# A change to a kernel

A Trainium2 kernel in raw Bass. Each change is traced through the code before it is run; then its result is given, and at the end why.

## The inputs

From the reference program:

~~~python
kernel_name = 'mk_cond_resid_d1_seqx_r4_ac04f9'
~~~

The reference program's inputs, by name, type and shape:

~~~text
x: float32 [32, 64, 1024]
cond_512: float32 [32, 128]
L0_cond_weights: float32 [4, 64, 64, 3]
L0_cond_biases: float32 [4, 64]
L0_cond_mod_w: float32 [4, 64, 128]
L0_cond_mod_b: float32 [4, 64]
~~~

## The kernel

This version passes the check below. Parts that the changes do not touch are left out, as marked.

~~~python
from contextlib import ExitStack
import concourse.bass as bass
from concourse import mybir
F32 = mybir.dt.float32
F32R = mybir.dt.float32r
ACT = mybir.ActivationFunctionType
ALU = mybir.AluOpType
AX_X = mybir.AxisListType.X
P = 128
PASSES = ((0, 0), (0, 1), (1, 0))
V_S0, V_A0, V_B0, V_E1, V_E2, V_D3, V_C, V_SB1, V_SB2, NVEC = range(10)
def modulated_conv_kernel(nc, x, cond, weights, biases, mod_w, mod_b, out):
    B, C, L = x.shape
    LAYERS, _, _, K = weights.shape
    STYLE = cond.shape[1]
    PAIRS = B // 2
    HALF = L // 2
    SCALE2 = 1.0 / (C * K * K)
    SCALE = float(SCALE2 ** 0.5)
    EPS = 1e-8
    BP = B + 2
    XW = L + 12
    NXS = HALF + 6
    NJ = (HALF + 4) // 2
    NM = HALF - 2
    NR, NA, NH = 5, 4, 7
    EDGE = 3
    ctx = ExitStack()
    with ctx:
        def sb(name, shape, dt=F32):
            return ctx.enter_context(nc.sbuf_tensor(name, shape, dt))
        def ps(name, shape):
            return ctx.enter_context(nc.psum_tensor(name, shape, F32))
        def sem(name):
            return ctx.enter_context(nc.semaphore(name))
        def per_slot(make, name, *a):
            return [make(f"{name}{s}", *a) for s in range(2)]
        ident = sb("ident", [P, P])
        wn = sb("wn", [C, LAYERS, C, K])
        mwn = sb("mwn", [P, 2, STYLE])
        cn = sb("cn", [B, STYLE])
        bn = sb("bn", [LAYERS, 2, C])
        biases2 = sb("biases2", [P, 2, LAYERS])
        mbias, bias = biases2[:, 0], biases2[:, 1]
        mwT = sb("mwT", [P, LAYERS, 2, C])
        cT = sb("cT", [P, B])
        style = sb("style", [P, LAYERS, B])
        style2 = sb("style2", [P, LAYERS, B])
        wsq = sb("wsq", [C, LAYERS, C, K])
        wsum = sb("wsum", [C, LAYERS, C])
        wsumT = sb("wsumT", [C, LAYERS, 2, C])
        dt_ = sb("dt_", [P, LAYERS, B])
        dq = sb("dq", [P, LAYERS, B])
        dr = sb("dr", [P, LAYERS, B])
        da = sb("da", [P, LAYERS, B])
        dm = sb("dm", [P, LAYERS, B])
        vec = sb("vec", [P, NVEC, BP])
# ... lines 58 to 61 left out
        G_mv = sb("G_mv", [P, NA, C])
        w0T = sb("w0T", [P, K, C])
        w0_st = sb("w0_st", [P, 2, P])
        w0_hl = sb("w0_hl", [P, 2, 2, P], F32R)
        y_st = sb("y_st", [C, 6, C])
        z_st = sb("z_st", [P, 3, P])
        o_st = sb("o_st", [P, 3, C])
# ... lines 69 to 76 left out
        xin = [per_slot(sb, f"xin{par}_", [P, XW]) for par in range(2)]
# ... lines 78 to 86 left out
        p_l0 = per_slot(ps, "p_l0", [P, 2, 512])
        p_out = per_slot(ps, "p_out", [P, 512])
        p_R = ps("p_R", [P, 512])
        p_H = ps("p_H", [P, 512])
        zeroed = sem("zeroed")
        ident_made = sem("ident_made")
        w_loaded = sem("w_loaded")
        mw_loaded = sem("mw_loaded")
        cond_loaded = sem("cond_loaded")
        b_loaded = sem("b_loaded")
        e_loaded = sem("e_loaded")
        x_loaded = [per_slot(sem, f"x_loaded{par}_") for par in range(2)]
        put = {n: sem(f"put_{n}") for n in ("styleT", "w0T", "w2T", "wsumT", "style", "demod", "GT", "FT",
                                            "x0e", "ye", "ze", "oe", "zc", "oc")}
        copied = {n: sem(f"copied_{n}") for n in ("styleT", "w0_st", "w0h", "G_mv", "F_st", "rest")}
        made = {n: sem(f"made_{n}") for n in ("wsum", "wsumT", "style2", "blur", "dt", "s0", "vec", "V", "w0l", "y_st",
                                              "zc", "xse", "x0e", "ye", "ze", "yc", "c", "oe")}
        dve_step = sem("dve_step")
        act_step = sem("act_step")
        sqrt_done = sem("sqrt_done")
# ... lines 107 to 125 left out
        def wait(eng, s, value):
            if not isinstance(value, int) or value > 0:
                eng.wait_ge(s, value)
        def col(v, n, lo=0, hi=P):
            return vec[lo:hi, v, bass.ds(n, 1)]
        block = ctx.enter_context(nc.Block())
        @block.gpsimd
        def _(pool):
            for par in range(2):
                for s in range(2):
                    pool.memset(xin[par][s][:, 0:2], 0.0).then_inc(zeroed, 1)
                    pool.memset(xin[par][s][:, L:XW], 0.0).then_inc(zeroed, 1)
            pool.memset(ident[:], 0.0).then_inc(zeroed, 1)
            pool.wait_ge(zeroed, 9)
            pool.affine_select(out=ident[:], in_=ident[:], compare_op=ALU.not_equal, fill=1.0, base=0,
                               pattern=[[-1, P]], channel_multiplier=1).then_inc(ident_made, 1)
            for t in (w0_st, V_st, vec, blur, xe, z_st, x0e, ye, ze):
                pool.memset(t[:], 0.0).then_inc(zeroed, 1)
            count = 18
            for s in range(2):
                for rows, block in ((slice(0, C), NH), (slice(C, P), 0)):
                    pool.wait_ge(zeroed, count)
                    pool.memset(H_st[s][rows, :, block, :].bitcast(F32), 0.0).then_inc(zeroed, 1)
                    count += 1
            pool.wait_ge(zeroed, count)
            pool.wait_ge(made["oe"], 1)
            def put_edges(p):
                for s in range(2):
                    wait(pool, stored[s], 16 * p)
                    n = p * 2 + s
                    pool.tensor_copy(ot[s][:, 0:EDGE], oe[:, bass.ds(n, 1), 0, :].rearrange("c a n -> c (a n)"))\
                        .then_inc(edge_put[s], 1)
                    pool.tensor_copy(ot[s][:, L - EDGE:L], oe[:, bass.ds(n, 1), 1, :].rearrange("c a n -> c (a n)"))\
                        .then_inc(edge_put[s], 1)
            put_edges(0)
            with pool.Fori(1, PAIRS) as p:
                put_edges(p)
        @block.sync
        def _(sp):
            sp.dma_start(wn[:], weights.rearrange("l o i k -> o l i k")).then_inc(w_loaded, 16)
            sp.dma_start(mwn[:], mod_w.rearrange("(t l) c s -> (l c) t s", t=2)).then_inc(mw_loaded, 16)
            sp.dma_start(cn[:], cond).then_inc(cond_loaded, 16)
            def load(s, p, par):
                n = p * 2 + s
                wait(sp, xl_made[s], p - 1)
                wait(sp, xr_made[s], p - 1)
                src = x[bass.ds(n, 1), :, :].rearrange("a c l -> (a c) l")
                sp.dma_start(xin[par][s][0:C, 2:2 + L], src).then_inc(x_loaded[par][s], 16)
                sp.dma_start(xin[par][s][C:P, 1:1 + L], src).then_inc(x_loaded[par][s], 16)
            def place_H(p):
                wait(sp, Hl_made, p + 1)
                wait(sp, main_done[1], p)
                sp.dma_start(H_st[1][0:C, :, 0:NH, :].bitcast(F32), H_hl[C:P].bitcast(F32)).then_inc(H_placed[1], 16)
                sp.dma_start(H_st[1][C:P, :, 1:NH + 1, :].bitcast(F32), H_hl[C:P].bitcast(F32)).then_inc(H_placed[1], 16)
            def store(s, p):
                n = p * 2 + s
                wait(sp, out_made[s], 2 * (p + 1))
                wait(sp, edge_put[s], 2 * (p + 1))
                dst = out[bass.ds(n, 1), :, :].rearrange("a c l -> (a c) l")
                sp.dma_start(dst, ot[s][:]).then_inc(stored[s], 16)
            sp.wait_ge(zeroed, 8)
            load(0, 0, 0)
            sp.dma_start(bn[:, 0, :], mod_b).then_inc(b_loaded, 16)
            sp.dma_start(bn[:, 1, :], biases).then_inc(b_loaded, 16)
            load(1, 0, 0)
            load(0, 1, 1)
            load(1, 1, 1)
            sp.wait_ge(zeroed, 14)
            sp.dma_start(xe[:, 0, :, 1:8], x[:, :, 0:7].rearrange("b c n -> c b n")).then_inc(e_loaded, 16)
            sp.dma_start(xe[:, 1, :, 0:7], x[:, :, L - 7:L].rearrange("b c n -> c b n")).then_inc(e_loaded, 16)
            place_H(0)
            def turn(p, par):
                load(0, p + 2, par)
                store(0, p)
                load(1, p + 2, par)
                place_H(p + 1)
                store(1, p)
            turn(0, 0)
            turn(1, 1)
            with sp.Fori(1, PAIRS // 2 - 1) as i:
                turn(i * 2, 0)
                turn(i * 2 + 1, 1)
            p = PAIRS - 2
            store(0, p)
            place_H(p + 1)
            store(1, p)
            for s in range(2):
                store(s, PAIRS - 1)
            for s in range(2):
                sp.wait_ge(stored[s], 16 * PAIRS)
        @block.tensor
        def _(pe):
            pe.wait_ge(ident_made, 1)
            pe.wait_ge(w_loaded, 16)
            def transpose_taps(bank, l):
                for k in range(K):
                    for h in range(2):
                        ins = pe.matmul(bank[h * C:(h + 1) * C, k * C:(k + 1) * C], wn[:, l, :, k],
                                        ident[0:C, 0:C], start=True, stop=True)
                return ins
            transpose_taps(p_out[0], 0).then_inc(put["w0T"], 1)
            pe.wait_ge(mw_loaded, 16)
            pe.wait_ge(cond_loaded, 16)
            for t in range(2):
                pe.transpose(p_l0[0][:, 0, t * P:(t + 1) * P], mwn[:, t, :], ident[:])
            pe.transpose(p_l0[0][:, 0, 2 * P:2 * P + B], cn[:], ident[0:B, 0:B]).then_inc(put["styleT"], 1)
            pe.wait_ge(made["wsum"], 1)
            for l in range(LAYERS):
                ins = pe.transpose(p_l0[1][0:C, 0, l * C:(l + 1) * C], wsum[:, l, :], ident[0:C, 0:C])
            ins.then_inc(put["wsumT"], 1)
            pe.wait_ge(b_loaded, 32)
            for j in range(2):
                b0 = LAYERS * B + j * LAYERS
                for h in range(2):
                    pe.matmul(p_l0[0][h * C:(h + 1) * C, 1, b0:b0 + LAYERS], bn[:, j, :], ident[0:LAYERS, 0:LAYERS],
                              start=True, stop=True)
            pe.wait_ge(copied["styleT"], 1)
            for l in range(LAYERS):
                ins = pe.matmul(p_l0[0][:, 1, l * B:(l + 1) * B], mwT[:, l].rearrange("p a c -> p (a c)"), cT[:],
                                start=True, stop=True)
            ins.then_inc(put["style"], 1)
            pe.wait_ge(made["blur"], 1)
            for m in range(NA):
                k0 = (NA - 1 - m) * C
                pe.transpose(p_out[1][:, k0:k0 + C], blur[:, 1, 2 * m:2 * m + 2, :].rearrange("p t i -> p (t i)"),
                             ident[0:C, 0:C])
            for m in range(3):
                k0 = (NA + m) * C
                ins = pe.transpose(p_out[1][:, k0:k0 + C],
                                   blur[:, 1, 2 * m + 1:2 * m + 3, :].rearrange("p t i -> p (t i)"),
                                   ident[0:C, 0:C])
            ins.then_inc(put["GT"], 1)
            pe.wait_ge(made["wsumT"], 1)
            pe.wait_ge(made["style2"], 1)
            for l in range(LAYERS):
                ins = pe.matmul(p_l0[1][:, 1, l * B:(l + 1) * B], wsumT[:, l].rearrange("p a c -> p (a c)"),
                                style2[0:C, l, :], start=True, stop=True)
            ins.then_inc(put["demod"], 1)
            for m in range(3):
                ins = pe.transpose(p_R[:, m * C:(m + 1) * C],
                                   blur[:, 0, 2 * m + 1:2 * m + 3, :].rearrange("p t i -> p (t i)"),
                                   ident[0:C, 0:C])
            ins.then_inc(put["FT"], 1)
            transpose_taps(p_H, 2).then_inc(put["w2T"], 1)
            def compose_R(s, p):
                wait(pe, Al_made[s], p + 1)
                if s == 0:
                    wait(pe, R_evac[1], p)
                else:
                    wait(pe, R_evac[0], p + 1)
                for q, (a, b) in enumerate(PASSES):
                    for st in range(2):
                        ins = pe.matmul(p_R[:, st * C:(st + NA) * C], V_hl[:, a, st, :],
                                        A_sb[s][:, b].rearrange("p a c -> p (a c)"),
                                        start=(q == 0 and st == 0), stop=(q == 2 and st == 1),
                                        skip_group_check=True)
                ins.then_inc(R_done[s], 1)
            def compose_H(p):
                wait(pe, Hl_made, p)
                wait(pe, R_evac[0], p + 1)
                wait(pe, R_evac[1], p + 1)
                for c in range(3):
                    for s in range(2):
                        ins = pe.matmul(p_H[s * C:(s + 1) * C, c * C:(c + NR) * C], F_st[:, c, :],
                                        R_sb[s][:].rearrange("p a c -> p (a c)"), start=(c == 0), stop=(c == 2),
                                        skip_group_check=True)
                ins.then_inc(H_done, 1)
            def layer0(s, p):
                wait(pe, xl_made[s], p + 1)
                wait(pe, x0_evac[s], p)
                for bank in range(2):
                    for q, (a, b) in enumerate(PASSES):
                        for st in range(2):
                            e0 = bank * NJ + st
                            ins = pe.matmul(p_l0[s][:, bank, 0:NJ], w0_hl[:, a, st, :], xs[s][:, b, e0:e0 + NJ],
                                            start=(q == 0 and st == 0), stop=(q == 2 and st == 1))
                ins.then_inc(l0_done[s], 1)
            def main(s, p):
                if s == 0:
                    wait(pe, H_placed[0], 2 * (p + 1))
                else:
                    wait(pe, H_placed[1], 32 * (p + 1))
                wait(pe, x0l_made[s], p + 1)
                wait(pe, out_made[s], 2 * p)
                for q, (a, b) in enumerate(PASSES):
                    for t in range(4):
                        blk = NH - 1 - 2 * t
                        ins = pe.matmul(p_out[s][:, 0:NM],
                                        H_st[s][:, a, blk:blk + 2, :].rearrange("p a c -> p (a c)"),
                                        x0[s][:, b, t:t + NM], start=(q == 0 and t == 0), stop=(q == 2 and t == 3))
                ins.then_inc(main_done[s], 1)
            pe.wait_ge(made["w0l"], 1)
            pe.wait_ge(made["style2"], 1)
            pe.wait_ge(copied["styleT"], 1)
            layer0(0, 0)
            pe.wait_ge(made["V"], 1)
            pe.wait_ge(copied["F_st"], 1)
            compose_R(0, 0)
            pe.wait_ge(made["dt"], 1)
            layer0(1, 0)
            compose_R(1, 0)
            pe.wait_ge(copied["rest"], 1)
            pe.wait_ge(made["yc"], 1)
            for k in range(3):
                ins = pe.matmul(p_out[1][:, 0:B], z_st[:, k, :], yc[:], start=(k == 0), stop=(k == 2))
            ins.then_inc(put["zc"], 1)
            compose_H(0)
            pe.wait_ge(made["zc"], 1)
            for k in range(3):
                ins = pe.matmul(p_out[1][0:C, 0:B], o_st[:, k, :], zc[:], start=(k == 0), stop=(k == 2))
            ins.then_inc(put["oc"], 1)
            pe.wait_ge(zeroed, 22)
            p_e = p_l0[1][:, 0]
            def edge_x0():
                pe.wait_ge(made["xse"], 1)
                pe.wait_ge(x0_evac[1], 1)
                for k in range(K):
                    ins = pe.matmul(p_e[0:C, 0:2 * B * 6], w0T[0:C, k, :], xse[:, :, :, k:k + 6],
                                    start=(k == 0), stop=(k == K - 1))
                ins.then_inc(put["x0e"], 1)
            def edge_y():
                pe.wait_ge(made["x0e"], 1)
                for k in range(K):
                    c = 4 - 2 * k
                    ins = pe.matmul(p_e[:, 0:2 * B * 5], y_st[:, c:c + 2, :].rearrange("p a c -> p (a c)"),
                                    x0e[:, :, :, k:k + 5], start=(k == 0), stop=(k == K - 1))
                ins.then_inc(put["ye"], 1)
            def edge_z():
                pe.wait_ge(made["ye"], 1)
                for k in range(3):
                    ins = pe.matmul(p_e[:, 0:2 * B * 4], z_st[:, k, :], ye[:, :, :, k:k + 4],
                                    start=(k == 0), stop=(k == 2))
                ins.then_inc(put["ze"], 1)
            def edge_out():
                pe.wait_ge(made["ze"], 1)
                for k in range(3):
                    ins = pe.matmul(p_e[0:C, 0:2 * B * EDGE], o_st[:, k, :], ze[:, :, :, k:k + EDGE],
                                    start=(k == 0), stop=(k == 2))
                ins.then_inc(put["oe"], 1)
            def turn(p):
                compose_R(0, p + 1)
                main(0, p)
                compose_R(1, p + 1)
                layer0(0, p + 1)
                compose_H(p + 1)
                main(1, p)
                layer0(1, p + 1)
            compose_R(0, 1)
            edge_x0()
            main(0, 0)
            edge_y()
            compose_R(1, 1)
            layer0(0, 1)
            edge_z()
            compose_H(1)
            pe.wait_ge(made["c"], 1)
            main(1, 0)
            edge_out()
            pe.wait_ge(made["oe"], 1)
            layer0(1, 1)
            with pe.Fori(1, PAIRS - 1) as p:
# ... lines 387 to 390 left out
        def _(act):
            def copy(o, a, signal=act_step):
                act.activation(o, a, ACT.Copy).then_inc(signal, 1)
            act.wait_ge(zeroed, 10)
            act.wait_ge(put["w0T"], 1)
            wT = p_out[0][:, 0:3 * C].rearrange("p (k c) -> p k c", c=C)
            copy(w0_st[0:C, 0, 0:C], wT[0:C, 0])
            copy(w0_st[C:P, 0, 0:C], wT[C:P, 1])
            copy(w0_st[C:P, 0, C:P], wT[C:P, 0])
            copy(w0_st[0:C, 1, 0:C], wT[0:C, 2])
            copy(w0_st[0:C, 1, C:P], wT[0:C, 1])
            copy(w0_st[C:P, 1, C:P], wT[C:P, 2], copied["w0_st"])
            act.wait_ge(put["styleT"], 1)
            copy(cT[:], p_l0[0][:, 0, 2 * P:2 * P + B])
            for h in range(2):
                copy(mwT[:, :, h, :], p_l0[0][:, 0, 0:2 * P].rearrange("p (l c) -> p l c", c=C),
                     copied["styleT"] if h else act_step)
            act.wait_ge(copied["w0_st"], 1)
            copy(w0_hl[:, 0], w0_st[:], copied["w0h"])
            act.wait_ge(put["GT"], 1)
            act.activation(G_mv[:], p_out[1][:, 0:NA * C].rearrange("p (a c) -> p a c", c=C), ACT.Copy,
                           scale=0.125).then_inc(copied["G_mv"], 1)
            def split_x(s, p, par, use):
                wait(act, x_loaded[par][s], 32 * (use + 1))
                wait(act, l0_done[s], p)
                act.activation(xs[s][:, 0, 0:NXS - 1], xin[par][s][:, 0:2 * NXS - 2:2], ACT.Copy,
                               scale=col(V_S0, p * 2 + s)).then_inc(xh_made[s], 1)
            def make_A(s, p):
                wait(act, R_done[s], p)
                act.activation(A_sb[s][:, 0], G_mv[:], ACT.Copy, scale=col(V_E2, p * 2 + s)).then_inc(Ah_made[s], 1)
            def evac_R(s, p):
                wait(act, R_done[s], p + 1)
                wait(act, H_done, p)
                act.activation(R_sb[s][:].rearrange("p a c -> p (a c)"), p_R[:, 0:NR * C], ACT.Copy,
                               scale=col(V_E1, p * 2 + s)).then_inc(R_evac[s], 1)
            def evac_x0(s, p):
                wait(act, l0_done[s], p + 1)
                wait(act, x0l_made[s], p)
                n = p * 2 + s
                act.activation(x0f[s][:], p_l0[s][:, :, 0:NJ], ACT.Identity, scale=col(V_A0, n),
                               bias=col(V_B0, n)).then_inc(x0_evac[s], 1)
            def evac_H(p):
                wait(act, H_done, p + 1)
                wait(act, H_placed[0], 2 * p)
                wait(act, H_placed[1], 32 * p)
                act.activation(H_hl[:, 0], p_H[:, 0:NH * C].rearrange("p (a c) -> p a c", c=C), ACT.Copy)\
                   .then_inc(Hh_made, 1)
            def residual(s, p, par):
                wait(act, out_made[s], 2 * (p - 1))
                act.activation(xr[par][s][:], xin[par][s][0:C, 2:2 + L], ACT.Identity, bias=col(V_C, p * 2 + s, 0, C))\
                   .then_inc(xr_made[s], 1)
            act.wait_ge(made["s0"], 1)
            split_x(0, 0, 0, 0)
            act.wait_ge(made["dt"], 1)
            act.activation(dq[:], dt_[:], ACT.Sqrt).then_inc(sqrt_done, 1)
            split_x(1, 0, 0, 0)
            act.wait_ge(put["FT"], 1)
            act.activation(F_st[:], p_R[:, 0:3 * C].rearrange("p (a c) -> p a c", c=C), ACT.Copy,
                           scale=0.25).then_inc(copied["F_st"], 1)
            act.wait_ge(made["vec"], 1)
            act.wait_ge(copied["G_mv"], 1)
            make_A(0, 0)
            make_A(1, 0)
            evac_x0(0, 0)
            evac_R(0, 0)
            make_A(0, 1)
            evac_R(1, 0)
            make_A(1, 1)
            act.wait_ge(zeroed, 15)
            act.wait_ge(put["w2T"], 1)
            act.activation(o_st[:], p_out[1][:, NA * C:(NA + 3) * C].rearrange("p (a c) -> p a c", c=C), ACT.Copy,
                           scale=0.125).then_inc(act_step, 1)
            copy(w0T[:], wT)
            w2T = p_H[:, 0:3 * C].rearrange("p (k c) -> p k c", c=C)
            copy(z_st[C:P, 0, 0:C], w2T[C:P, 0])
            copy(z_st[0:C, 1, 0:C], w2T[0:C, 1])
            copy(z_st[0:C, 1, C:P], w2T[0:C, 0])
            copy(z_st[C:P, 1, 0:C], w2T[C:P, 2])
            copy(z_st[C:P, 1, C:P], w2T[C:P, 1])
            copy(z_st[0:C, 2, C:P], w2T[0:C, 2], copied["rest"])
            evac_x0(1, 0)
            evac_H(0)
            act.wait_ge(made["c"], 1)
            residual(0, 0, 0)
            residual(1, 0, 0)
            def turn(p, par, use):
                split_x(0, p + 1, 1 - par, use)
                evac_R(0, p + 1)
                make_A(0, p + 2)
                split_x(1, p + 1, 1 - par, use)
                residual(0, p + 1, 1 - par)
                evac_R(1, p + 1)
                make_A(1, p + 2)
                residual(1, p + 1, 1 - par)
                evac_x0(0, p + 1)
                evac_H(p + 1)
                evac_x0(1, p + 1)
            turn(0, 0, 0)
            with act.Fori(0, PAIRS // 2 - 1) as i:
                turn(i * 2 + 1, 1, i + 1)
                turn(i * 2 + 2, 0, i + 1)
        @block.vector
        def _(dve):
            n_step = [0]
            def step(ins, name=None):
                if name:
                    ins.then_inc(made[name], 1)
                    last[0] = (made[name], 1)
                else:
                    n_step[0] += 1
                    ins.then_inc(dve_step, 1)
                    last[0] = (dve_step, n_step[0])
            last = [None]
            def then():
                dve.wait_ge(*last[0])
            def tt(o, a, b, op, name=None):
                step(dve.tensor_tensor(o, a, b, op), name)
            def ts(o, a, s1, s2=None, op0=ALU.mult, op1=ALU.bypass, name=None):
                if s2 is None:
                    step(dve.tensor_scalar(o, a, s1, None, op0), name)
                else:
                    step(dve.tensor_scalar(o, a, s1, s2, op0, op1), name)
            def stt(o, a, s1, b, op0, op1, name=None):
                step(dve.scalar_tensor_tensor(out=o, in0=a, scalar=s1, in1=b, op0=op0, op1=op1), name)
            dve.wait_ge(w_loaded, 16)
            tt(wsq[:], wn[:], wn[:], ALU.mult)
            then()
            step(dve.tensor_reduce(wsum[:], wsq[:], AX_X, ALU.add), "wsum")
            dve.wait_ge(zeroed, 13)
            w = [wn[:, 1:4:2, :, k] for k in range(K)]
            u = [blur[:, :, c + 1, :] for c in range(6)]
            stt(u[1], w[0], 3.0, w[1], ALU.mult, ALU.add)
# ... lines 523 to 528 left out
            then()
            tt(u[2], u[2], w[2], ALU.add)
            tt(u[3], u[3], w[0], ALU.add, "blur")
            dve.wait_ge(put["wsumT"], 1)
            for h in range(2):
                ts(wsumT[:, :, h, :], p_l0[1][0:C, 0, 0:LAYERS * C].rearrange("p (l c) -> p l c", c=C), 1.0,
                   name="wsumT" if h else None)
            dve.wait_ge(put["style"], 1)
            ts(biases2[:].rearrange("p j l -> p (j l)"), p_l0[0][:, 1, LAYERS * B:LAYERS * (B + 2)], 1.0)
            then()
            tt(style[:], p_l0[0][:, 1, 0:LAYERS * B].rearrange("p (l b) -> p l b", b=B),
               mbias.unsqueeze(2).to_broadcast([P, LAYERS, B]), ALU.add)
            then()
            tt(style2[:], style[:], style[:], ALU.mult, "style2")
            dve.wait_ge(zeroed, 12)
            ts(vec[:, V_S0, 0:B], style[:, 0, :], 1.0, name="s0")
            ts(vec[:, V_B0, 0:B], style[:, 1, :], 1.0)
            tt(vec[:, V_E1, 0:B], style[:, 2, :], style[:, 1, :], ALU.mult)
            ts(vec[:, V_SB1, 0:B], style[:, 2, :], bias[:, 1:2])
            ts(vec[:, V_SB2, 0:B], style[:, 3, :], bias[:, 2:3])
            dve.wait_ge(put["demod"], 1)
            ts(dt_[:], p_l0[1][:, 1, 0:LAYERS * B].rearrange("p (l b) -> p l b", b=B), SCALE2, EPS,
               ALU.mult, ALU.add, "dt")
            dve.wait_ge(copied["w0h"], 1)
            tt(w0_hl[:, 1], w0_st[:], w0_hl[:, 0].bitcast(F32), ALU.subtract, "w0l")
            dve.wait_ge(sqrt_done, 1)
            step(dve.reciprocal(dr[:], dq[:]))
            def make_A(s, p):
                wait(dve, Ah_made[s], p + 1)
                dve.scalar_tensor_tensor(out=A_sb[s][:, 1], in0=G_mv[:], scalar=col(V_E2, p * 2 + s),
                                         in1=A_sb[s][:, 0].bitcast(F32), op0=ALU.mult, op1=ALU.subtract)\
                    .then_inc(Al_made[s], 1)
            def split_x(s, p, par):
                wait(dve, xh_made[s], p + 1)
                dve.scalar_tensor_tensor(out=xs[s][:, 1, 0:NXS - 1], in0=xin[par][s][:, 0:2 * NXS - 2:2],
                                         scalar=col(V_S0, p * 2 + s), in1=xs[s][:, 0, 0:NXS - 1].bitcast(F32),
                                         op0=ALU.mult, op1=ALU.subtract).then_inc(xl_made[s], 1)
            def split_x0(s, p):
                wait(dve, x0_evac[s], p + 1)
                wait(dve, main_done[s], p)
                src = x0f[s][:].rearrange("p a j -> p (a j)")
                dve.tensor_copy(x0[s][:, 0, :], src).then_inc(x0h_made[s], 1)
                dve.wait_ge(x0h_made[s], p + 1)
                dve.tensor_tensor(x0[s][:, 1, :], src, x0[s][:, 0, :].bitcast(F32), ALU.subtract)\
                    .then_inc(x0l_made[s], 1)
            def evac_H(p):
                wait(dve, Hh_made, p + 1)
                dve.tensor_tensor(H_hl[:, 1], p_H[:, 0:NH * C].rearrange("p (a c) -> p a c", c=C),
                                  H_hl[:, 0].bitcast(F32), ALU.subtract).then_inc(Hl_made, 1)
                dve.wait_ge(Hl_made, p + 1)
                wait(dve, main_done[0], p)
                for h in range(2):
                    dve.tensor_copy(H_st[0][h * C:(h + 1) * C, :, h:h + NH, :], H_hl[0:C].bitcast(F32))\
                       .then_inc(H_placed[0], 1)
            def finish(s, p, par):
                wait(dve, main_done[s], p + 1)
                wait(dve, xr_made[s], p + 1)
                wait(dve, stored[s], 16 * p)
                n = p * 2 + s
                k = NM - 1
                for h, (m0, c0) in enumerate(((1, EDGE + 1), (0, EDGE))):
                    cols = slice(c0, c0 + 2 * k - 1, 2)
                    dve.scalar_tensor_tensor(out=ot[s][:, cols], in0=p_out[s][h * C:(h + 1) * C, m0:m0 + k],
                                             scalar=col(V_D3, n, h * C, (h + 1) * C), in1=xr[par][s][:, cols],
                                             op0=ALU.mult, op1=ALU.add).then_inc(out_made[s], 1)
            split_x(0, 0, 0)
            then()
            tt(da[:], dr[:], dr[:], ALU.mult)
            then()
            tt(da[:], da[:], dt_[:], ALU.mult)
# ... lines 599 to 601 left out
            tt(dm[:], dr[:], da[:], ALU.mult)
            then()
            tt(vec[:, V_E2, 0:B], style[:, 3, :], dm[:, 2, :], ALU.mult)
            tt(vec[:, V_A0, 0:B], dm[:, 1, :], dm[:, 0, :], ALU.mult)
            ts(vec[:, V_B0, 0:B], dm[:, 1, :], bias[:, 0:1])
            ts(vec[:, V_D3, 0:B], dm[:, 3, :], 1.0, name="vec")
            V = [wn[:, 2, :, K - 1 - b] for b in range(K)]
            ts(V_st[0:C, 0, 0:C], V[0], 1.0)
            ts(V_st[C:P, 0, 0:C], V[1], 1.0)
# ... lines 611 to 616 left out
            then()
            tt(V_hl[:, 1], V_st[:], V_hl[:, 0].bitcast(F32), ALU.subtract, "V")
            make_A(0, 0)
            split_x(1, 0, 0)
            make_A(1, 0)
            ts(yc[:], vec[:, V_SB1, 0:B], 2.0, name="yc")
            ts(y_st[:], blur[:, 0, 1:7, :], 0.25, name="y_st")
            split_x0(0, 0)
            make_A(0, 1)
            make_A(1, 1)
            def bc(v, rows, width):
                return vec[rows, v, 0:B].unsqueeze(2).to_broadcast([rows.stop - rows.start, B, width])
            lo, all_ = slice(0, C), slice(0, P)
            dve.wait_ge(put["zc"], 1)
            tt(zc[:], p_out[1][:, 0:B], vec[:, V_E2, 0:B], ALU.mult)
            then()
            tt(zc[:], zc[:], vec[:, V_SB2, 0:B], ALU.add, "zc")
            split_x0(1, 0)
            evac_H(0)
            dve.wait_ge(put["oc"], 1)
            tt(vec[0:C, V_C, 0:B], p_out[1][0:C, 0:B], vec[0:C, V_D3, 0:B], ALU.mult)
            then()
            ts(vec[0:C, V_C, 0:B], vec[0:C, V_C, 0:B], bias[0:C, 3:4], op0=ALU.add, name="c")
            dve.wait_ge(zeroed, 18)
            dve.wait_ge(e_loaded, 32)
            for side in range(2):
                tt(xse[:, side], xe[:, side], bc(V_S0, lo, 8), ALU.mult, "xse" if side else None)
            def edge(dst, src, rows, width, scale, offset, name, times=1.0):
                d = [dst[:, side, :, 1 - side:1 - side + width] for side in range(2)]
                for side in range(2):
                    a = src[rows, side * B * width:(side + 1) * B * width].rearrange("p (b n) -> p b n", n=width)
                    tt(d[side], a, bc(scale, rows, width), ALU.mult)
                then()
                for side in range(2):
                    stt(d[side], bc(offset, rows, width), times, d[side], ALU.mult, ALU.add,
                        name if side and name else None)
            p_e = p_l0[1][:, 0]
            def edge_x0():
                dve.wait_ge(put["x0e"], 1)
                edge(x0e, p_e, lo, 6, V_A0, V_B0, "x0e")
            def edge_y():
                dve.wait_ge(put["ye"], 1)
                edge(ye, p_e, all_, 5, V_E1, V_SB1, None, 2.0)
                then()
                stt(ye[0:C, 0, :, 1], vec[0:C, V_SB1, 0:B], -0.25, ye[0:C, 0, :, 1], ALU.mult, ALU.add)
                stt(ye[C:P, 1, :, 4], vec[C:P, V_SB1, 0:B], -0.25, ye[C:P, 1, :, 4], ALU.mult, ALU.add, "ye")
            def edge_z():
                dve.wait_ge(put["ze"], 1)
                edge(ze, p_e, all_, 4, V_E2, V_SB2, "ze")
            def edge_out():
                dve.wait_ge(put["oe"], 1)
                for op in range(3):
                    for side in range(2):
                        d = oe[:, :, side, :]
                        if op == 0:
                            a = p_e[0:C, side * B * EDGE:(side + 1) * B * EDGE]
                            tt(d, a.rearrange("p (b n) -> p b n", n=EDGE), bc(V_D3, lo, EDGE), ALU.mult)
                        elif op == 1:
                            ts(d, d, bias[0:C, 3:4], op0=ALU.add)
                        else:
                            first = 4 if side else 1
                            tt(d, d, xe[:, side, :, first:first + EDGE], ALU.add, "oe" if side else None)
                    if op < 2:
                        then()
            def turn(p, par):
                split_x(0, p + 1, 1 - par)
                make_A(0, p + 2)
                split_x(1, p + 1, 1 - par)
                finish(0, p, par)
                make_A(1, p + 2)
                split_x0(0, p + 1)
                evac_H(p + 1)
                finish(1, p, par)
                split_x0(1, p + 1)
            split_x(0, 1, 1)
            split_x(1, 1, 1)
            edge_x0()
            make_A(0, 2)
            finish(0, 0, 0)
            edge_y()
            make_A(1, 2)
            split_x0(0, 1)
            edge_z()
            evac_H(1)
            finish(1, 0, 0)
            edge_out()
            split_x0(1, 1)
# ... lines 704 to 708 left out
_INS = ["x", "cond_512", "L0_cond_weights", "L0_cond_biases", "L0_cond_mod_w", "L0_cond_mod_b"]
def kernel(**inputs):
# ... lines 711 to 716 left out
    for name in _INS:
        a = _np.ascontiguousarray(inputs[name])
        arrays[f"in_{name}_dram"] = a
        args.append(nc.dram_tensor(f"in_{name}_dram", a.shape, _mybir.dt.from_np(a.dtype), kind="ExternalInput").ap())
    shape = inputs["x"].shape
    args.append(nc.dram_tensor("out_0_dram", shape, _mybir.dt.float32, kind="ExternalOutput").ap())
# ... lines 723 to 726 left out
~~~

## The check

Each version is built for the chip and then run in the instruction-level simulator with its race detector on. The run must end, and the outputs must be finite and agree with the reference within bounds. A version can fail by a data race, a semaphore race, a deadlock, NaN or inf, wrong values, a read of memory that it has not written, or a refusal by the build. The simulator fills memory that was never written with NaN and refuses most reads of bytes that still belong to an earlier tile.

## Change 1, to the kernel above

~~~diff
--- before.py
+++ after.py
@@ -62,6 +62,7 @@
         G_mv = sb("G_mv", [P, NA, C])
         w0T = sb("w0T", [P, K, C])
         w0_st = sb("w0_st", [P, 2, P])
+        sqrt_warm = sb("sqrt_warm", [P, 2])
         w0_hl = sb("w0_hl", [P, 2, 2, P], F32R)
         y_st = sb("y_st", [C, 6, C])
         z_st = sb("z_st", [P, 3, P])
@@ -96,7 +97,7 @@
         b_loaded = sem("b_loaded")
         e_loaded = sem("e_loaded")
         x_loaded = [per_slot(sem, f"x_loaded{par}_") for par in range(2)]
-        put = {n: sem(f"put_{n}") for n in ("styleT", "w0T", "w2T", "wsumT", "style", "demod", "GT", "FT",
+        put = {n: sem(f"put_{n}") for n in ("styleT", "w02T", "wsumT", "style", "demod", "GT", "FT",
                                             "x0e", "ye", "ze", "oe", "zc", "oc")}
         copied = {n: sem(f"copied_{n}") for n in ("styleT", "w0_st", "w0h", "G_mv", "F_st", "rest")}
         made = {n: sem(f"made_{n}") for n in ("wsum", "wsumT", "style2", "blur", "dt", "s0", "vec", "V", "w0l", "y_st",
@@ -131,6 +132,9 @@
         block = ctx.enter_context(nc.Block())
         @block.gpsimd
         def _(pool):
+            pool.dma_start(cn[:], cond).then_inc(cond_loaded, 16)
+            pool.dma_start(bn[:, 0, :], mod_b).then_inc(b_loaded, 16)
+            pool.dma_start(bn[:, 1, :], biases).then_inc(b_loaded, 16)
             for par in range(2):
                 for s in range(2):
                     pool.memset(xin[par][s][:, 0:2], 0.0).then_inc(zeroed, 1)
@@ -162,9 +166,8 @@
                 put_edges(p)
         @block.sync
         def _(sp):
+            sp.dma_start(mwn[:], mod_w.rearrange("(t l) c s -> (l c) t s", t=2)).then_inc(mw_loaded, 16)
             sp.dma_start(wn[:], weights.rearrange("l o i k -> o l i k")).then_inc(w_loaded, 16)
-            sp.dma_start(mwn[:], mod_w.rearrange("(t l) c s -> (l c) t s", t=2)).then_inc(mw_loaded, 16)
-            sp.dma_start(cn[:], cond).then_inc(cond_loaded, 16)
             def load(s, p, par):
                 n = p * 2 + s
                 wait(sp, xl_made[s], p - 1)
@@ -185,8 +188,6 @@
                 sp.dma_start(dst, ot[s][:]).then_inc(stored[s], 16)
             sp.wait_ge(zeroed, 8)
             load(0, 0, 0)
-            sp.dma_start(bn[:, 0, :], mod_b).then_inc(b_loaded, 16)
-            sp.dma_start(bn[:, 1, :], biases).then_inc(b_loaded, 16)
             load(1, 0, 0)
             load(0, 1, 1)
             load(1, 1, 1)
@@ -216,23 +217,11 @@
         @block.tensor
         def _(pe):
             pe.wait_ge(ident_made, 1)
-            pe.wait_ge(w_loaded, 16)
-            def transpose_taps(bank, l):
-                for k in range(K):
-                    for h in range(2):
-                        ins = pe.matmul(bank[h * C:(h + 1) * C, k * C:(k + 1) * C], wn[:, l, :, k],
-                                        ident[0:C, 0:C], start=True, stop=True)
-                return ins
-            transpose_taps(p_out[0], 0).then_inc(put["w0T"], 1)
             pe.wait_ge(mw_loaded, 16)
             pe.wait_ge(cond_loaded, 16)
             for t in range(2):
                 pe.transpose(p_l0[0][:, 0, t * P:(t + 1) * P], mwn[:, t, :], ident[:])
             pe.transpose(p_l0[0][:, 0, 2 * P:2 * P + B], cn[:], ident[0:B, 0:B]).then_inc(put["styleT"], 1)
-            pe.wait_ge(made["wsum"], 1)
-            for l in range(LAYERS):
-                ins = pe.transpose(p_l0[1][0:C, 0, l * C:(l + 1) * C], wsum[:, l, :], ident[0:C, 0:C])
-            ins.then_inc(put["wsumT"], 1)
             pe.wait_ge(b_loaded, 32)
             for j in range(2):
                 b0 = LAYERS * B + j * LAYERS
@@ -244,6 +233,24 @@
                 ins = pe.matmul(p_l0[0][:, 1, l * B:(l + 1) * B], mwT[:, l].rearrange("p a c -> p (a c)"), cT[:],
                                 start=True, stop=True)
             ins.then_inc(put["style"], 1)
+            pe.wait_ge(w_loaded, 16)
+            for l in (0, 2):
+                for k in range(K):
+                    c0 = (l // 2 * K + k) * C
+                    for h in range(2):
+                        ins = pe.matmul(p_out[0][h * C:(h + 1) * C, c0:c0 + C], wn[:, l, :, k], ident[0:C, 0:C],
+                                        start=True, stop=True)
+            ins.then_inc(put["w02T"], 1)
+            pe.wait_ge(made["wsum"], 1)
+            for l in range(LAYERS):
+                ins = pe.transpose(p_l0[1][0:C, 0, l * C:(l + 1) * C], wsum[:, l, :], ident[0:C, 0:C])
+            ins.then_inc(put["wsumT"], 1)
+            pe.wait_ge(made["wsumT"], 1)
+            pe.wait_ge(made["style2"], 1)
+            for l in range(LAYERS):
+                ins = pe.matmul(p_l0[1][:, 1, l * B:(l + 1) * B], wsumT[:, l].rearrange("p a c -> p (a c)"),
+                                style2[0:C, l, :], start=True, stop=True)
+            ins.then_inc(put["demod"], 1)
             pe.wait_ge(made["blur"], 1)
             for m in range(NA):
                 k0 = (NA - 1 - m) * C
@@ -255,18 +262,11 @@
                                    blur[:, 1, 2 * m + 1:2 * m + 3, :].rearrange("p t i -> p (t i)"),
                                    ident[0:C, 0:C])
             ins.then_inc(put["GT"], 1)
-            pe.wait_ge(made["wsumT"], 1)
-            pe.wait_ge(made["style2"], 1)
-            for l in range(LAYERS):
-                ins = pe.matmul(p_l0[1][:, 1, l * B:(l + 1) * B], wsumT[:, l].rearrange("p a c -> p (a c)"),
-                                style2[0:C, l, :], start=True, stop=True)
-            ins.then_inc(put["demod"], 1)
             for m in range(3):
                 ins = pe.transpose(p_R[:, m * C:(m + 1) * C],
                                    blur[:, 0, 2 * m + 1:2 * m + 3, :].rearrange("p t i -> p (t i)"),
                                    ident[0:C, 0:C])
             ins.then_inc(put["FT"], 1)
-            transpose_taps(p_H, 2).then_inc(put["w2T"], 1)
             def compose_R(s, p):
                 wait(pe, Al_made[s], p + 1)
                 if s == 0:
@@ -318,22 +318,24 @@
             pe.wait_ge(made["style2"], 1)
             pe.wait_ge(copied["styleT"], 1)
             layer0(0, 0)
+            pe.wait_ge(made["dt"], 1)
+            layer0(1, 0)
             pe.wait_ge(made["V"], 1)
             pe.wait_ge(copied["F_st"], 1)
             compose_R(0, 0)
-            pe.wait_ge(made["dt"], 1)
-            layer0(1, 0)
             compose_R(1, 0)
+            compose_H(0)
             pe.wait_ge(copied["rest"], 1)
             pe.wait_ge(made["yc"], 1)
             for k in range(3):
                 ins = pe.matmul(p_out[1][:, 0:B], z_st[:, k, :], yc[:], start=(k == 0), stop=(k == 2))
             ins.then_inc(put["zc"], 1)
-            compose_H(0)
+            compose_R(0, 1)
             pe.wait_ge(made["zc"], 1)
             for k in range(3):
                 ins = pe.matmul(p_out[1][0:C, 0:B], o_st[:, k, :], zc[:], start=(k == 0), stop=(k == 2))
             ins.then_inc(put["oc"], 1)
+            layer0(0, 1)
             pe.wait_ge(zeroed, 22)
             p_e = p_l0[1][:, 0]
             def edge_x0():
@@ -370,14 +372,12 @@
                 compose_H(p + 1)
                 main(1, p)
                 layer0(1, p + 1)
-            compose_R(0, 1)
+            main(0, 0)
             edge_x0()
-            main(0, 0)
+            compose_R(1, 1)
             edge_y()
-            compose_R(1, 1)
-            layer0(0, 1)
+            compose_H(1)
             edge_z()
-            compose_H(1)
             pe.wait_ge(made["c"], 1)
             main(1, 0)
             edge_out()
@@ -391,8 +391,15 @@
         def _(act):
             def copy(o, a, signal=act_step):
                 act.activation(o, a, ACT.Copy).then_inc(signal, 1)
+            act.wait_ge(zeroed, 1)
+            act.activation(sqrt_warm[:], xin[0][0][:, 0:2], ACT.Sqrt, bias=1.0)
+            act.wait_ge(put["styleT"], 1)
+            copy(cT[:], p_l0[0][:, 0, 2 * P:2 * P + B])
+            for h in range(2):
+                copy(mwT[:, :, h, :], p_l0[0][:, 0, 0:2 * P].rearrange("p (l c) -> p l c", c=C),
+                     copied["styleT"] if h else act_step)
             act.wait_ge(zeroed, 10)
-            act.wait_ge(put["w0T"], 1)
+            act.wait_ge(put["w02T"], 1)
             wT = p_out[0][:, 0:3 * C].rearrange("p (k c) -> p k c", c=C)
             copy(w0_st[0:C, 0, 0:C], wT[0:C, 0])
             copy(w0_st[C:P, 0, 0:C], wT[C:P, 1])
@@ -400,16 +407,8 @@
             copy(w0_st[0:C, 1, 0:C], wT[0:C, 2])
             copy(w0_st[0:C, 1, C:P], wT[0:C, 1])
             copy(w0_st[C:P, 1, C:P], wT[C:P, 2], copied["w0_st"])
-            act.wait_ge(put["styleT"], 1)
-            copy(cT[:], p_l0[0][:, 0, 2 * P:2 * P + B])
-            for h in range(2):
-                copy(mwT[:, :, h, :], p_l0[0][:, 0, 0:2 * P].rearrange("p (l c) -> p l c", c=C),
-                     copied["styleT"] if h else act_step)
             act.wait_ge(copied["w0_st"], 1)
             copy(w0_hl[:, 0], w0_st[:], copied["w0h"])
-            act.wait_ge(put["GT"], 1)
-            act.activation(G_mv[:], p_out[1][:, 0:NA * C].rearrange("p (a c) -> p a c", c=C), ACT.Copy,
-                           scale=0.125).then_inc(copied["G_mv"], 1)
             def split_x(s, p, par, use):
                 wait(act, x_loaded[par][s], 32 * (use + 1))
                 wait(act, l0_done[s], p)
@@ -444,6 +443,9 @@
             act.wait_ge(made["dt"], 1)
             act.activation(dq[:], dt_[:], ACT.Sqrt).then_inc(sqrt_done, 1)
             split_x(1, 0, 0, 0)
+            act.wait_ge(put["GT"], 1)
+            act.activation(G_mv[:], p_out[1][:, 0:NA * C].rearrange("p (a c) -> p a c", c=C), ACT.Copy,
+                           scale=0.125).then_inc(copied["G_mv"], 1)
             act.wait_ge(put["FT"], 1)
             act.activation(F_st[:], p_R[:, 0:3 * C].rearrange("p (a c) -> p a c", c=C), ACT.Copy,
                            scale=0.25).then_inc(copied["F_st"], 1)
@@ -454,38 +456,47 @@
             evac_x0(0, 0)
             evac_R(0, 0)
             make_A(0, 1)
+            evac_x0(1, 0)
             evac_R(1, 0)
             make_A(1, 1)
             act.wait_ge(zeroed, 15)
-            act.wait_ge(put["w2T"], 1)
             act.activation(o_st[:], p_out[1][:, NA * C:(NA + 3) * C].rearrange("p (a c) -> p a c", c=C), ACT.Copy,
                            scale=0.125).then_inc(act_step, 1)
             copy(w0T[:], wT)
-            w2T = p_H[:, 0:3 * C].rearrange("p (k c) -> p k c", c=C)
+            w2T = p_out[0][:, 3 * C:6 * C].rearrange("p (k c) -> p k c", c=C)
             copy(z_st[C:P, 0, 0:C], w2T[C:P, 0])
             copy(z_st[0:C, 1, 0:C], w2T[0:C, 1])
             copy(z_st[0:C, 1, C:P], w2T[0:C, 0])
             copy(z_st[C:P, 1, 0:C], w2T[C:P, 2])
             copy(z_st[C:P, 1, C:P], w2T[C:P, 1])
             copy(z_st[0:C, 2, C:P], w2T[0:C, 2], copied["rest"])
-            evac_x0(1, 0)
+            split_x(0, 1, 1, 0)
             evac_H(0)
+            evac_R(0, 1)
+            make_A(0, 2)
+            evac_x0(0, 1)
+            split_x(1, 1, 1, 0)
             act.wait_ge(made["c"], 1)
             residual(0, 0, 0)
             residual(1, 0, 0)
+            evac_R(1, 1)
+            make_A(1, 2)
+            evac_H(1)
+            residual(0, 1, 1)
+            residual(1, 1, 1)
+            evac_x0(1, 1)
             def turn(p, par, use):
                 split_x(0, p + 1, 1 - par, use)
                 evac_R(0, p + 1)
                 make_A(0, p + 2)
                 split_x(1, p + 1, 1 - par, use)
-                residual(0, p + 1, 1 - par)
                 evac_R(1, p + 1)
                 make_A(1, p + 2)
+                evac_x0(0, p + 1)
+                residual(0, p + 1, 1 - par)
+                evac_H(p + 1)
                 residual(1, p + 1, 1 - par)
-                evac_x0(0, p + 1)
-                evac_H(p + 1)
                 evac_x0(1, p + 1)
-            turn(0, 0, 0)
             with act.Fori(0, PAIRS // 2 - 1) as i:
                 turn(i * 2 + 1, 1, i + 1)
                 turn(i * 2 + 2, 0, i + 1)
@@ -516,6 +527,19 @@
             tt(wsq[:], wn[:], wn[:], ALU.mult)
             then()
             step(dve.tensor_reduce(wsum[:], wsq[:], AX_X, ALU.add), "wsum")
+            dve.wait_ge(put["style"], 1)
+            dve.wait_ge(zeroed, 12)
+            ts(biases2[:].rearrange("p j l -> p (j l)"), p_l0[0][:, 1, LAYERS * B:LAYERS * (B + 2)], 1.0)
+            then()
+            tt(style[:], p_l0[0][:, 1, 0:LAYERS * B].rearrange("p (l b) -> p l b", b=B),
+               mbias.unsqueeze(2).to_broadcast([P, LAYERS, B]), ALU.add)
+            then()
+            ts(vec[:, V_S0, 0:B], style[:, 0, :], 1.0, name="s0")
+            tt(style2[:], style[:], style[:], ALU.mult, "style2")
+            dve.wait_ge(put["wsumT"], 1)
+            for h in range(2):
+                ts(wsumT[:, :, h, :], p_l0[1][0:C, 0, 0:LAYERS * C].rearrange("p (l c) -> p l c", c=C), 1.0,
+                   name="wsumT" if h else None)
             dve.wait_ge(zeroed, 13)
             w = [wn[:, 1:4:2, :, k] for k in range(K)]
             u = [blur[:, :, c + 1, :] for c in range(6)]
@@ -529,30 +553,9 @@
             then()
             tt(u[2], u[2], w[2], ALU.add)
             tt(u[3], u[3], w[0], ALU.add, "blur")
-            dve.wait_ge(put["wsumT"], 1)
-            for h in range(2):
-                ts(wsumT[:, :, h, :], p_l0[1][0:C, 0, 0:LAYERS * C].rearrange("p (l c) -> p l c", c=C), 1.0,
-                   name="wsumT" if h else None)
-            dve.wait_ge(put["style"], 1)
-            ts(biases2[:].rearrange("p j l -> p (j l)"), p_l0[0][:, 1, LAYERS * B:LAYERS * (B + 2)], 1.0)
-            then()
-            tt(style[:], p_l0[0][:, 1, 0:LAYERS * B].rearrange("p (l b) -> p l b", b=B),
-               mbias.unsqueeze(2).to_broadcast([P, LAYERS, B]), ALU.add)
-            then()
-            tt(style2[:], style[:], style[:], ALU.mult, "style2")
-            dve.wait_ge(zeroed, 12)
-            ts(vec[:, V_S0, 0:B], style[:, 0, :], 1.0, name="s0")
-            ts(vec[:, V_B0, 0:B], style[:, 1, :], 1.0)
-            tt(vec[:, V_E1, 0:B], style[:, 2, :], style[:, 1, :], ALU.mult)
-            ts(vec[:, V_SB1, 0:B], style[:, 2, :], bias[:, 1:2])
-            ts(vec[:, V_SB2, 0:B], style[:, 3, :], bias[:, 2:3])
             dve.wait_ge(put["demod"], 1)
             ts(dt_[:], p_l0[1][:, 1, 0:LAYERS * B].rearrange("p (l b) -> p l b", b=B), SCALE2, EPS,
                ALU.mult, ALU.add, "dt")
-            dve.wait_ge(copied["w0h"], 1)
-            tt(w0_hl[:, 1], w0_st[:], w0_hl[:, 0].bitcast(F32), ALU.subtract, "w0l")
-            dve.wait_ge(sqrt_done, 1)
-            step(dve.reciprocal(dr[:], dq[:]))
             def make_A(s, p):
                 wait(dve, Ah_made[s], p + 1)
                 dve.scalar_tensor_tensor(out=A_sb[s][:, 1], in0=G_mv[:], scalar=col(V_E2, p * 2 + s),
@@ -591,7 +594,11 @@
                     dve.scalar_tensor_tensor(out=ot[s][:, cols], in0=p_out[s][h * C:(h + 1) * C, m0:m0 + k],
                                              scalar=col(V_D3, n, h * C, (h + 1) * C), in1=xr[par][s][:, cols],
                                              op0=ALU.mult, op1=ALU.add).then_inc(out_made[s], 1)
+            dve.wait_ge(copied["w0h"], 1)
+            tt(w0_hl[:, 1], w0_st[:], w0_hl[:, 0].bitcast(F32), ALU.subtract, "w0l")
             split_x(0, 0, 0)
+            dve.wait_ge(sqrt_done, 1)
+            step(dve.reciprocal(dr[:], dq[:]))
             then()
             tt(da[:], dr[:], dr[:], ALU.mult)
             then()
@@ -602,9 +609,10 @@
             tt(dm[:], dr[:], da[:], ALU.mult)
             then()
             tt(vec[:, V_E2, 0:B], style[:, 3, :], dm[:, 2, :], ALU.mult)
+            tt(vec[:, V_E1, 0:B], style[:, 2, :], style[:, 1, :], ALU.mult)
             tt(vec[:, V_A0, 0:B], dm[:, 1, :], dm[:, 0, :], ALU.mult)
-            ts(vec[:, V_B0, 0:B], dm[:, 1, :], bias[:, 0:1])
-            ts(vec[:, V_D3, 0:B], dm[:, 3, :], 1.0, name="vec")
+            ts(vec[:, V_B0, 0:B], dm[:, 1, :], bias[:, 0:1], name="vec")
+            split_x(1, 0, 0)
             V = [wn[:, 2, :, K - 1 - b] for b in range(K)]
             ts(V_st[0:C, 0, 0:C], V[0], 1.0)
             ts(V_st[C:P, 0, 0:C], V[1], 1.0)
@@ -617,22 +625,26 @@
             then()
             tt(V_hl[:, 1], V_st[:], V_hl[:, 0].bitcast(F32), ALU.subtract, "V")
             make_A(0, 0)
-            split_x(1, 0, 0)
             make_A(1, 0)
+            ts(vec[:, V_D3, 0:B], dm[:, 3, :], 1.0)
+            ts(vec[:, V_SB1, 0:B], style[:, 2, :], bias[:, 1:2])
+            ts(vec[:, V_SB2, 0:B], style[:, 3, :], bias[:, 2:3])
+            then()
             ts(yc[:], vec[:, V_SB1, 0:B], 2.0, name="yc")
             ts(y_st[:], blur[:, 0, 1:7, :], 0.25, name="y_st")
             split_x0(0, 0)
             make_A(0, 1)
+            split_x0(1, 0)
             make_A(1, 1)
             def bc(v, rows, width):
                 return vec[rows, v, 0:B].unsqueeze(2).to_broadcast([rows.stop - rows.start, B, width])
             lo, all_ = slice(0, C), slice(0, P)
+            evac_H(0)
             dve.wait_ge(put["zc"], 1)
             tt(zc[:], p_out[1][:, 0:B], vec[:, V_E2, 0:B], ALU.mult)
             then()
             tt(zc[:], zc[:], vec[:, V_SB2, 0:B], ALU.add, "zc")
-            split_x0(1, 0)
-            evac_H(0)
+            split_x(0, 1, 1)
             dve.wait_ge(put["oc"], 1)
             tt(vec[0:C, V_C, 0:B], p_out[1][0:C, 0:B], vec[0:C, V_D3, 0:B], ALU.mult)
             then()
@@ -688,16 +700,15 @@
                 evac_H(p + 1)
                 finish(1, p, par)
                 split_x0(1, p + 1)
-            split_x(0, 1, 1)
+            make_A(0, 2)
             split_x(1, 1, 1)
+            finish(0, 0, 0)
             edge_x0()
-            make_A(0, 2)
-            finish(0, 0, 0)
+            split_x0(0, 1)
             edge_y()
             make_A(1, 2)
-            split_x0(0, 1)
+            evac_H(1)
             edge_z()
-            evac_H(1)
             finish(1, 0, 0)
             edge_out()
             split_x0(1, 1)
~~~

### Trace

1. Diff inventory.
- SBUF: new `sqrt_warm` [P, 2], 8 bytes per partition.
- Semaphores: `put["w0T"]` and `put["w2T"]` become `put["w02T"]`.
- Pool: the DMAs of `cn` and `bn` (`cond_loaded`, `b_loaded`) move here, ahead of the memsets.
- SP: `mwn` before `wn`; the `cn` and `bn` DMAs go.
- PE preamble: styleT, biases, style, then taps 0 and 2 into `p_out[0]`, then wsumT, demod, GT, FT.
- PE start-up: `layer0(1, 0)`, `compose_H(0)`, `compose_R(0, 1)`, `layer0(0, 1)` and the edge stages move.
- ACT: a warm-up Sqrt reads `xin[0][0][:, 0:2]`; the styleT copies come first; G_mv is later; `turn(0, 0, 0)` is written out; the order in `turn` changes.
- DVE: style before blur; `vec` columns, w0l, reciprocal and split moved; start-up reordered.

2. Names. `w02T` is incremented once by the last tap matmul and awaited by ACT with `act.wait_ge(put["w02T"], 1)`. No printed line still uses `w0T` or `w2T` as a `put` key. `w2T = p_out[0][:, 3 * C:6 * C]` matches `c0 = (l // 2 * K + k) * C` with K = 3: l = 2 starts at 3C = 192 and ends at 384, inside the 512 columns of one bank.

3. Warm-up Sqrt. The lines are `act.wait_ge(zeroed, 1)` and `act.activation(sqrt_warm[:], xin[0][0][:, 0:2], ACT.Sqrt, bias=1.0)`. Who wrote the input? The first Pool memset is `xin[par][s][:, 0:2]` with par = 0, s = 0, carrying the first `zeroed` increment. The moved Pool DMAs increment other semaphores. The read therefore sees written zeros, and sqrt(1) is finite. The output is read by nobody.

4. Does anything write those input bytes afterwards? `load(0, 0, 0)` issues `sp.dma_start(xin[par][s][0:C, 2:2 + L], src)` and `sp.dma_start(xin[par][s][C:P, 1:1 + L], src)`. The first begins at column 2 and misses the read. The second begins at column 1 on partitions 64 to 127. The warm-up reads columns 0 and 1 on all 128 partitions. The overlap is column 1 of partitions 64 to 127, four bytes on each.

5. What orders that DMA after the ACT read? SP waits before it are `sp.wait_ge(zeroed, 8)` and, inside `load`, `wait(sp, xl_made[s], p - 1)` and `wait(sp, xr_made[s], p - 1)`. With p = 0 the value is -1, and `wait` emits nothing for a value that is not above 0. `zeroed` is incremented by Pool alone. The warm-up has no `then_inc`, so no semaphore carries its completion anywhere. ACT's first later contact with the buffer is `wait(act, x_loaded[par][s], 32 * (use + 1))`, which orders later ACT reads after the DMA, not the DMA after this read. Pool reaching `zeroed` = 8 does not require ACT to have passed its wait at 1. The Trainium skill says that the engines are independent processors synchronised only through semaphores. The pair is therefore an unordered read and write of the same SBUF bytes. In time the read may well come first, since seven more memsets follow, but that is timing and not an order.

6. PE preamble, PSUM. styleT goes to `p_l0[0]` bank 0, and biases and style to bank 1, so the ACT copies of bank 0 can overlap the bias matmuls without sharing a bank. Style follows `copied["styleT"]`. DVE reads bank 1 after `put["style"]`; `layer0(0, 0)` overwrites both banks after `style2` and `copied["styleT"]`, and the `then()` before `style2` covers the PSUM reads. wsumT is in `p_l0[1]` bank 0 and demod in bank 1; `layer0(1, 0)` comes after `made["dt"]`, which follows both DVE reads.

7. `p_out[0]` is held from `w02T` until ACT's `copied["rest"]`. PE's first later write there is `main(0, 0)`, after `pe.wait_ge(copied["rest"], 1)`. `p_out[1]` holds GT until o_st, also ahead of `rest`; the zc matmul waits for the same. `p_H` no longer holds taps, so `compose_H(0)` may precede `rest`.

8. Start-up waits, preamble. PE: styleT, style, w02T, wsumT, demod, blur. DVE: wsum, style, s0, style2, wsumT, blur, demod, dt, w0h, w0l, `split_x(0, 0)`, sqrt. ACT: styleT, w02T, w0h, s0, `split_x(0)`, dt, sqrt, `split_x(1)`, GT, FT, vec. Each awaited item is earlier on its producer, so no cycle arises. DVE's `split_x(1, 0, 0)` follows `vec`, and PE's `layer0(1, 0)` waits only for that.

9. First pair. `compose_R` for both slots needs `make_A` on ACT after `vec`, then DVE. ACT's `evac_x0(1, 0)` needs `l0_done[1]` = 1, and PE issues that before `compose_R(0, 0)`. `compose_H(0)` needs `R_evac` 1 on both slots. DVE `evac_H(0)` waits for `Hh_made` 1, which ACT makes after `rest` and `split_x(0, 1, 1, 0)`. DVE then does zc, which PE awaits after `compose_R(0, 1)`; that needs `Al_made[0]` = 2, already made. `layer0(0, 1)` needs `xl_made[0]` = 2; DVE's `split_x(0, 1, 1)` is before its oc wait, so that is reachable.

10. Second pair. ACT `evac_R(0, 1)` needs `R_done[0]` = 2 and `H_done` = 1. `make_A(1, 2)` needs `R_done[1]` = 2, from PE `compose_R(1, 1)` after edge_x0's matmuls; these need `xse`, which DVE makes after `c`. DVE's `finish(0, 0, 0)` needs `main_done[0]` = 1 and `xr_made[0]` = 1, both reachable. `compose_H(1)` needs `Hl_made` 1 and `R_evac` 2; ACT `evac_H(1)` then needs `H_placed` 2 and 32, from DVE and SP `place_H(0)`. edge_z comes after `compose_H(1)` on PE and after `evac_H(1)` on DVE, consistent.

11. Values. `V_E1`, `V_A0` and `V_B0` are written before the `vec` increment, and `V_E2` too. `V_D3`, `V_SB1` and `V_SB2` come later but ahead of a `then()` and of every printed consumer (yc, zc, oc, edges, finish). The dropped early write of `V_B0` was overwritten anyway. The steady `turn` on ACT only permutes stages that carry their own waits; `residual` still follows the xin load through `split_x`, and SP's reload waits for both `xl_made` and `xr_made`.

12. Weighing. The rest of the reorder closes on waits. Step 5 does not: the warm-up read of `xin[0][0]`, column 1, upper half, and the DMA of `load(0, 0, 0)` have no order between them on any schedule, so a detector that works by ordering should report it early in the run. The remaining doubt is whether the detector flags a read-before-write pair that happens to be well spaced. A data race is forecast.

Verdict before the run: it fails with a data race (chance of passing: 17 in 100).

### Result

The version failed with a data race.

~~~text
RaceCondition: Single-core race (core 0)
WRITE(xin0_0) without proper synchronization with prior op READ(xin0_0) which is Activation instruction #1, but this WRITE is only synchronized with Activation instructions through #0. The current op is SDMA packets on HWDGE queue of SP (qSPDynamicHW) engines 0,1,2,3,4,5,6,7,8,9,10,11,12,13,14,15 (#3 on engine 0).
Prior Instruction I-657 : ACT Activation wait:S[zeroed]>=1 out=[dt.float32@sqrt_warm_set:[[2, 128], [1, 2]]] in=[dt.float32@xin0_0_set:[[1036, 128], [1, 2]], 1, 1, 0] func=ActivationFunctionType.Sqrt 
Current Instruction I-140 :  SP DMACopy out=[dt.float32@xin0_0_set+66305:[[1036, 64], [1, 1024]]] in=[dt.float32@in_x_dram_set:[[1024, 64], [1, 1024]]] queue=qSPDynamicHW mode=Copy oob_is_err=True cce_op=AluOpType.bypass single_packet=False ant_dge_precooked=False  update:S[x_loaded0_0]+=16
~~~

## Trying a fix

Step 5 found this fault: the READ, I-657, is the warm-up Sqrt; the WRITE, I-140, is the second copy of `load(0, 0, 0)`. Its offset 66305 equals 64 * 1036 + 1, column 1 of partition 64, inside the two columns read.

~~~diff
--- before.py
+++ after.py
@@ -393,5 +393,5 @@
                 act.activation(o, a, ACT.Copy).then_inc(signal, 1)
             act.wait_ge(zeroed, 1)
-            act.activation(sqrt_warm[:], xin[0][0][:, 0:2], ACT.Sqrt, bias=1.0)
+            act.activation(sqrt_warm[:, 0:1], xin[0][0][:, 0:1], ACT.Sqrt, bias=1.0)
             act.wait_ge(put["styleT"], 1)
             copy(cT[:], p_l0[0][:, 0, 2 * P:2 * P + B])
~~~

Column 0 of `xin[0][0]` is written only by the first Pool memset, which the wait for `zeroed` at 1 covers; every load starts at column 1 or 2. The narrower Sqrt therefore shares no byte with a DMA, and no count or allocation changes. The remaining risk is a second fault in the reordered start-up, which the early race stopped the run from reaching; its waits appear to close, so a pass is likely. Chance of passing: 87 in 100.

The patched version passed the check.

The run confirms the patch in the simulator; the patched version was not run on a chip. The patch cures the fault: the Sqrt now shares no byte with a load, so no order is needed. The warm-up and the reordering stay; only column 1 of `sqrt_warm`, which no printed line reads, is given up. Reading `xin[0][0][:, L + 2:L + 4]` after `zeroed` reaches 2 would also avoid both loads.

## Why change 1 failed

The deciding rule is in the Trainium skill's overview: engines run in parallel and synchronise only through semaphores. Before the change, ACT first read `xin` after its wait for `x_loaded`, and SP's wait for `zeroed` ordered the loads after the Pool memsets; neither wait covers an earlier ACT read.

On a chip the order is missing too, but the only bytes affected feed `sqrt_warm`, which no printed line reads, so a late read would most likely leave the output right (not run).

The trace in hindsight. The forecast of a data race was right. Steps 4 and 5 decided it. One sentence of step 5 goes too far: the missing `then_inc` does not mean that "no semaphore carries its completion anywhere". A later ACT increment also covers the ACT instructions before it: PE reads all of `mwT` and `cT` after `copied["styleT"]` alone, though the earlier copies signal only `act_step`, and the message likewise counts Activation instructions "through #0". No such increment reaches SP or Pool ahead of `load(0, 0, 0)`, so the conclusion of step 5 holds. The result settles step 12's doubt: the detector does flag this read before the write, though seven further memsets lie between the two in `zeroed`. Steps 6 to 11 found no second fault; the patched version keeps all that reordering and passes, which supports them for the simulator. The lines left out were not needed for the finding, though step 11's "every printed consumer" is limited to what is printed.

To carry over. When a warm-up instruction reads a borrowed buffer, compare its exact columns and partitions with every later write to it, and look for a semaphore that carries the read's completion to the writer; a result nobody uses does not remove the race.
